# A change to a kernel

A Trainium2 kernel in raw Bass for eight cores. Each change is traced through the code before it is run; then its result is given, and at the end why.

## The inputs

From the reference program:

~~~python
kernel_name = 'mk_conv_attn_hybrid_d2_conv_nchw512_59d656'
~~~

The reference program's inputs, by name, type and shape, before any split over the cores:

~~~text
x: float32 [8, 512, 32, 32]
L0_conv_gn_w: float32 [512]
L0_conv_gn_b: float32 [512]
L0_conv_w_qkv: float32 [1536, 512]
L0_conv_b_qkv: float32 [1536]
L0_conv_w_proj: float32 [512, 512]
L0_conv_b_proj: float32 [512]
L1_attn_W_qkv: float32 [1536, 512]
L1_attn_b_qkv: float32 [1536]
L1_attn_W_out: float32 [512, 512]
L1_attn_b_out: float32 [512]
L1_ffn_qidx: int32 [512, 512]
L1_ffn_scales: float32 [4096]
L1_ffn_W: float32 [512, 512]
~~~

## The kernel

This version passes the check below. Parts that the changes do not touch are left out, as marked.

~~~python
from contextlib import ExitStack
import concourse.bass as bass
import numpy as np
from concourse import mybir
F32 = mybir.dt.float32
F32R = mybir.dt.float32r
I32 = mybir.dt.int32
ALU = mybir.AluOpType
ACT = mybir.ActivationFunctionType
AX_X = mybir.AxisListType.X
CORES = 8
P = 128
C, L = 512, 1024
CH = C // P
HEADS = 8
HD = C // HEADS
PAIRS = HEADS // 2
HALF = 512
SC = L // P
UNITS = PAIRS * SC
# ... lines 21 to 24 left out
HI, LO = 0, 1
ALL_PASSES = (0, 1, 2)
SPLITS = ((HI, HI), (LO, HI), (HI, LO))
Q_SCALE = HD ** -0.5
NF4 = (-1.0, -0.6961928009986877, -0.5250730514526367, -0.39491748809814453, -0.28444138169288635,
       -0.18477343022823334, -0.09105003625154495, 0.0, 0.07958029955625534, 0.16093020141124725,
# ... lines 31 to 93 stand in the diff
            w_kv, w_q, w_out, w_ffn, qidx, scales, b_k1, b_v1, vectors1, consts, out):
    with ExitStack() as ctx:
        def sem(name):
            return ctx.enter_context(nc.semaphore(name))
# ... lines 98 to 100 left out
        def place(name, at, shape, dt=F32):
            size = int(np.prod(shape[1:])) * 4
            assert at * KB + size <= room, (name, at * KB + size, room)
            return nc.alloc_sbuf_tensor_at(name, shape, dt, offset=base + int(at * KB))
# ... lines 105 to 110 left out
        wkv_raw = place("wkv_raw", 32, [P, CH, 2 * C])
# ... lines 112 to 118 left out
        nf4_w = place("nf4_w", 72, [P, CH, C])
# ... lines 120 to 122 left out
        m1 = place("m1", 80, [P, 2, CH, C], F32R)
        scaled = place("scaled", 80, [P, 4, HALF])
# ... lines 125 to 135 stand in the diff
        raw_p = place("raw_p", 160, [P, CH, C])
        raw_qk = place("raw_qk", 176, [P, PAIRS, CH, 2 * P])
        a_sb = place("a_sb", 160, [P, 2, CH, L], F32R)
        a_whole = place("a_whole", 176, [P, CH, L])
# ... lines 140 to 146 stand in the diff
        bv1_rows = place("bv1_rows", 195, [P, C])
        ctx_sb = place("ctx_sb", 197, [P, PAIRS, P])
        k_max_run = place("k_max_run", 199, [P, C])
        bv0_rows = place("bv0_rows", 201, [P, C])
        total = place("total", 201, [P, HALF])
        w_total = [total, place("w_total1", 188, [P, HALF])]
# ... lines 153 to 156 left out
        MEAN_OF, ONES, IDENT = range(3)
        small_at = [205.0]
        def small(name, shape):
            at = small_at[0]
            small_at[0] += -(-int(np.prod(shape[1:])) * 4 // 32) * 32 / KB
            return place(name, at, shape)
        bias0 = small("bias0", [P, 5, CH])
        BQ, BK, BP, GW, GB = range(5)
        bias1 = small("bias1", [P, 2, CH])
        BQ1, BO1 = range(2)
# ... lines 167 to 174 stand in the diff
         k_inv, m_bias, ob) = (small(n, [P, CH]) for n in (
             "g_mean", "dev", "dev2", "spread", "g_var", "g_rstd", "g_scale", "g_tmp", "g_shift", "wl_sum", "wl_mean",
             "wq_sum", "wq_mean", "k_max", "k_inv", "m_bias", "ob"))
        var_eps = small("var_eps", [P, 4, 4])
        rstd = small("rstd", [P, 4, 4])
        vec_split = place("vec_split", small_at[0], [P, 2, 4], F32R)
        s_ps = [ctx.enter_context(nc.psum_tensor(f"scores{h}", [P, L], F32)) for h in range(2)]
        pv_ps = ctx.enter_context(nc.psum_tensor("pv_ps", [P, L], F32))
        fill_ps = [ctx.enter_context(nc.psum_tensor(f"fill{i}", [P, HALF], F32)) for i in range(2)]
        tile_ps = [fill_ps[0][:, :], fill_ps[1][:, :], pv_ps[:, 0:HALF], pv_ps[:, HALF:L]]
# ... lines 185 to 192 left out
        const_loaded, x_loaded, qk_loaded = sem("const_loaded"), [[sem(f"x_loaded{i}{h}") for h in range(2)] for i in range(CH)], [
            sem(f"qk_loaded{i}") for i in range(PAIRS)]
        wv_loaded, bv0_loaded, wp_loaded, const1_loaded = (sem(n) for n in (
            "wv_loaded", "bv0_loaded", "wp_loaded", "const1_loaded"))
        nf4_q_loaded, nf4_scale_loaded, wkv_loaded, rows1_loaded = (sem(n) for n in (
# ... lines 198 to 204 stand in the diff
        qk_hi, qk_split, wv_hi, wv_split, wp_hi, wp_split = (sem(n) for n in (
            "wqk_hi", "wqk_split", "wv_hi", "wv_split", "wp_hi", "wp_split"))
        ready = {k: sem(f"{k}_tile_ready") for k in ("QK", "V", "W")}
        evacuated = {k: sem(f"{k}_tile_evacuated") for k in ("QK", "V", "W")}
# ... lines 209 to 214 stand in the diff
        nf4_lined, nf4_folded, nf4_scaled, nf4_zero_set = (sem(n) for n in ("nf4_lined", "nf4_folded", "nf4_scaled", "nf4_zero_set"))
        w_summed, wkv_hi, wkv_split = (sem(n) for n in ("w_summed", "wkv_hi", "wkv_split"))
        made = {k: sem(f"l1_{k}_made") for k in ("H", "K", "V", "WF", "M", "A", "O", "Y")}
        left = {k: sem(f"l1_{k}_left_psum") for k in ("H", "K", "V", "WF", "M", "A", "O", "Y")}
        t_hi, t_lo, t2_ready, t2_hi, t2_lo = (sem(n) for n in ("t_hi", "t_lo", "t2_ready", "t2_hi", "t2_lo"))
# ... lines 220 to 234 left out
        mb_made, mb_left, ob_made, ob_ready, biased = (sem(n) for n in ("mb_made", "mb_left", "ob_made", "ob_ready", "biased"))
        scaled_ready, stored = sem("scaled_ready"), sem("stored")
        def cols(half):
            return slice(half * HALF, (half + 1) * HALF)
        def tile_count(t):
# ... lines 240 to 256 stand in the diff
            sp.dma_start(gmat[:, :], group_mean).then_inc(const_loaded, 16)
            sp.dma_start(bias0[:, :, :], vectors0).then_inc(const_loaded, 16)
            sp.dma_start(raw_qk[:, 0, :, :], w_qk[:, 0, :, :]).then_inc(qk_loaded[0], 16)
            sp.dma_start(raw_v[:, :, :], w_v).then_inc(wv_loaded, 16)
            sp.dma_start(bv0_rows[:, :], b_v0.partition_broadcast(P)).then_inc(bv0_loaded, 16)
            for pair in range(1, PAIRS):
                sp.dma_start(raw_qk[:, pair, :, :], w_qk[:, pair, :, :]).then_inc(qk_loaded[pair], 16)
            sp.dma_start(cst[:, :, :], consts).then_inc(const1_loaded, 16)
            sp.dma_start(bias1[:, :, :], vectors1).then_inc(const1_loaded, 16)
            sp.wait_ge(xn_hi, 8)
# ... lines 267 to 284 stand in the diff
            sp.wait_ge(nf4_folded, NF4_TOTAL)
            sp.dma_start(bk_rows[:, :], b_k1.partition_broadcast(P)).then_inc(rows1_loaded, 16)
            sp.dma_start(bv1_rows[:, :], b_v1.partition_broadcast(P)).then_inc(rows1_loaded, 16)
            sp.wait_ge(wkv_split, CH)
            sp.dma_start(wffn_raw[:, :, :], w_ffn).then_inc(wffn_loaded, 16)
# ... lines 290 to 300 left out
        def _(pe):
            def split_product(out_ps, stationary, moving, steps=None, before_chunk=None):
                all_steps = [(c, a, m) for c in range(CH) for a, m in SPLITS]
                chunk = None
                for k in steps or range(len(all_steps)):
# ... lines 306 to 309 left out
                    mm = pe.matmul(out_ps, stationary(a, c), moving(m, c), start=(k == 0), stop=(k == len(all_steps) - 1))
                return mm
# ... lines 312 to 320 stand in the diff
                        pe.wait_ge(xn_hi, CH * half + c + 1)
                        if 2 in passes:
                            pe.wait_ge(xn_lo[c % 2], 2 * half + c // 2 + 1)
                if t[0] in "QK":
                    kind, pair, half = t
                    pe.wait_ge(qk_split, 2 * pair + (1 if kind == "Q" else 2))
                    n = 0 if kind == "Q" else P
                    mm = split_product(bank, lambda a, c: wqk[pair][:, a, c, n:n + P],
                                       lambda m, c: xn[:, m, c, cols(half)], steps, lambda c: input_ready(c, half))
                elif t[0] == "V":
                    s = t[1]
                    pe.wait_ge(wv_split, CH)
                    mm = split_product(bank, lambda a, c: xn[:, a, c, s * P:(s + 1) * P], lambda m, c: wv[:, m, c, :], steps,
                                       lambda c: input_ready(c, s // 4))
                else:
                    pe.wait_ge(w_summed, 3 * (t[1] + 1))
                    pe.wait_ge(const1_loaded, 32)
# ... lines 338 to 367 stand in the diff
                if n >= 4:
                    kind, j = MAIN[n - 4]
                    pe.wait_ge(left[kind], j + 1)
                return main_ps[MAIN_BANK[t]]
            def projection(j, chunks):
# ... lines 373 to 382 stand in the diff
                                   lambda m, c: a_sb[:, m, c, cols(half)], [3 * c + n for c in chunks for n in range(3)],
                                   lambda c: pe.wait_ge(a_done, 2 * c + half + 1) if c < CH - 1 else pe.wait_ge(a_last, half + 1))
                if CH - 1 in chunks:
                    mm.then_inc(made["H"], 1)
# ... lines 387 to 391 left out
            for _ in range(WARM_UP):
                pe.matmul(pv_ps[:, HALF:HALF + P], gmat[:, :], gmat[:, :], start=True, stop=True)
            for c in range(CH):
                for passes in ((0, 1), (2,)):
                    for t in PROLOGUE[:2]:
# ... lines 397 to 418 stand in the diff
                    pe.wait_ge(centred, CH * job)
                pe.matmul(rows_ps, cst[:, MEAN_OF, :], totals[job % 2][:, :], start=True, stop=True).then_inc(mean_ready, 1)
            def variance(job):
                pe.wait_ge(sq_total_ready, job + 1)
                for n in range(4):
                    mm = pe.matmul(var_ps[:, job, n:n + 1], totals[job % 2][:, n * P:(n + 1) * P], cst[:, MEAN_OF, 0:1], start=True, stop=True)
# ... lines 425 to 492 left out
            def ffn_out(j, chunks):
# ... lines 494 to 497 left out
                if j < 7:
                    mm = split_product(bank, lambda a, c: wf[:, a, c, o * P:(o + 1) * P], lambda m, c: t2_split[:, m, c, cols(half)],
                                       steps_of(chunks), lambda c: pe.wait_ge(t2_lo, CH * half + c + 1))
                    if CH - 1 in chunks:
                        mm.then_inc(made["Y"], 1)
                else:
                    pe.wait_ge(centred, CH * 4)
                    for ps, part in zip(last_ps, LAST_PARTS):
# ... lines 506 to 515 stand in the diff
            for j in range(4, 8):
                projection(j, FIRST)
                if j == 5:
                    mean(0)
                projection(j, SECOND)
# ... lines 521 to 576 left out
        def _(act):
            def split_qk_weights(pair):
                act.wait_ge(qk_loaded[pair], 16)
                for n, scale in ((0, Q_SCALE), (P, 1.0)):
                    nc.scalar.activation(wqk[pair][:, HI, :, n:n + P], raw_qk[:, pair, :, n:n + P], ACT.Copy, scale=scale)\
                        .then_inc(qk_hi, 1)
            def qk_tile(t):
# ... lines 584 to 603 stand in the diff
                    act.wait_ge(wp_split, CH)
# ... lines 605 to 611 stand in the diff
            def attention_hi_of_raw(pair):
                for half in range(2):
                    act.wait_ge(a_raw, 2 * pair + half + 1)
                    nc.scalar.activation(a_sb[:, HI, pair, cols(half)], a_whole[:, pair, cols(half)], ACT.Copy).then_inc(a_hi, 1)
            split_qk_weights(0)
            act.wait_ge(gn_chain, 10)
            for n in range(8):
                half, c = n // CH, n % CH
                nc.scalar.activation(xn[:, HI, c, cols(half)], x_in[:, c, cols(half)], ACT.Identity, scale=g_scale[:, c:c + 1],
                                     bias=g_shift[:, c:c + 1]).then_inc(xn_hi, 1)
            act.wait_ge(wv_loaded, 16)
            for c in range(0, CH, 2):
                nc.scalar.activation(wv[:, HI, c:c + 2, :], raw_v[:, c:c + 2, :], ACT.Copy).then_inc(wv_hi, 2)
# ... lines 625 to 646 stand in the diff
                for c in W_HI.get(k, ()):
                    act.wait_ge(ready["QK"], 16)
                    act.wait_ge(evacuated["W"], CH + c + 1)
                    nc.scalar.activation(wkv[:, HI, c, :], wkv_raw[:, c, :], ACT.Copy).then_inc(wkv_hi, 1)
            attention_hi(PAIRS - 1)
# ... lines 652 to 715 left out
        def _(dve):
            def split_qk_weights(pair):
                for n in range(2):
                    dve.wait_ge(qk_hi, 2 * pair + n + 1)
                    at = slice(n * P, (n + 1) * P)
                    hi, lo, raw = wqk[pair][:, HI, :, at].bitcast(F32), wqk[pair][:, LO, :, at], raw_qk[:, pair, :, at]
                    nc.vector.scalar_tensor_tensor(out=lo, in0=raw, scalar=(Q_SCALE, 1.0)[n], in1=hi, op0=ALU.mult,
                                                   op1=ALU.subtract).then_inc(qk_split, 1)
# ... lines 724 to 747 stand in the diff
                    if t[0] == "V":
# ... lines 749 to 771 stand in the diff
                        dve.wait_ge(nf4_folded, step - 1)
                    before = nf4_zero[:, 0:1].to_broadcast([P, C]) if j == 0 else upper
                    ins = nc.vector.scalar_tensor_tensor(out=upper, in0=line, scalar=NF4[first], in1=before, op0=ALU.add, op1=ALU.max)
                else:
                    if j > 1:
# ... lines 777 to 797 stand in the diff
            for i in range(CH):
# ... lines 799 to 802 left out
                ins = nc.vector.bn_aggr(mv[:, i, :], st[:, i, :, :])
# ... lines 804 to 823 left out
            for half in range(2):
                for c in range(CH):
                    nc.vector.tensor_scalar(xn_scaled[:, c, cols(half)], x_in[:, c, cols(half)], g_scale[:, c:c + 1],
                                            g_shift[:, c:c + 1], ALU.mult, ALU.add).then_inc(x_scaled, 1)
                    if c % 2 == 1:
                        dve.wait_ge(x_scaled, CH * half + c)
                        dve.wait_ge(xn_hi, CH * half + c)
                        nc.vector.tensor_tensor(xn[:, LO, c - 1, cols(half)], xn_scaled[:, c - 1, cols(half)], xn[:, HI, c - 1, cols(half)].bitcast(F32), ALU.subtract)\
# ... lines 832 to 854 stand in the diff
                nc.vector.tensor_tensor(a_sb[:, LO, PAIRS - 1, cols(half)], pv_ps[:, cols(half)],
                                        a_sb[:, HI, PAIRS - 1, cols(half)].bitcast(F32), ALU.subtract).then_inc(a_last, 1)
# ... lines 857 to 899 left out
                nc.vector.scalar_tensor_tensor(out=ke[:, n, :], in0=main_ps[MAIN_BANK["K", n]], scalar=rstd[:, n // 4, n % 4:n % 4 + 1],
                                               in1=bk_rows[:, :], op0=ALU.mult, op1=ALU.add).then_inc(left["K"], 1)
# ... lines 902 to 1081 left out
        def _(pool):
# ... lines 1083 to 1097 left out
            def attention_lo(pair, half):
                pool.wait_ge(a_hi, 2 * pair + half + 1)
                nc.gpsimd.tensor_tensor(a_sb[:, LO, pair, cols(half)], a_whole[:, pair, cols(half)],
                                        a_sb[:, HI, pair, cols(half)].bitcast(F32), ALU.subtract).then_inc(a_done, 1)
            def nf4_line_of(step):
                c, j = step // PIECES, step % PIECES
                first, slope = NF4_LINES[j][0], NF4_SLOPE[j]
                if NF4_LINES[j] == (6, "A"):
# ... lines 1106 to 1142 stand in the diff
                half, buffer, before = job % 2, totals[job % 2], 4 * (job // 2) + (2 if squares else 0)
                if squares:
# ... lines 1145 to 1194 left out
def kernel(**inputs):
# ... lines 1196 to 1225 left out
        "vectors1": columns(b1[:C], a["L1_attn_b_out"]),
        "consts": np.stack([np.full((P, P), 1 / C, np.float32), np.ones((P, P), np.float32), np.eye(P, dtype=np.float32)], axis=1),
# ... lines 1228 to 1234 stand in the diff
    r = run_bass_kernel_spmd(nc, in_maps, core_ids=list(range(CORES)))
    y = np.stack([r.results[core]["out_0"] for core in range(CORES)])
    return np.ascontiguousarray(y.transpose(0, 2, 1, 3)).reshape(CORES, C, 32, 32)
~~~

## The check

Each version is built for the chip and then run in the instruction-level simulator with its race detector on. The run must end, and the outputs must be finite and agree with the reference within bounds. A version can fail by a data race, a semaphore race, a deadlock, NaN or inf, wrong values, a read of memory that it has not written, or a refusal by the build. The simulator fills memory that was never written with NaN and refuses most reads of bytes that still belong to an earlier tile.

## Change 1, to the kernel above

~~~diff
--- before.py
+++ after.py
@@ -31,63 +31,67 @@
        0.24611230194568634, 0.33791524171829224, 0.44070982933044434, 0.5626170039176941,
        0.7229568362236023, 1.0)
 QK_ORDER = [("K", 0, 0), ("Q", 0, 0), ("Q", 0, 1), ("K", 0, 1)]
-QK_ORDER += [(kind, pair, half) for pair in range(1, PAIRS) for half in range(2) for kind in ("Q", "K")]
+QK_ORDER += [(kind, pair, half) for pair in range(1, PAIRS) for kind in ("Q", "K") for half in range(2)]
 FIRST, SECOND, WHOLE = (0, 1), (2, 3), (0, 1, 2, 3)
+DUOS = UNITS // 2
 PROLOGUE = QK_ORDER[:4] + [("V", 0)]
 FILL = {
-    0: [(("V", 1), WHOLE), (("V", 2), WHOLE)],
-    1: [(("V", 3), WHOLE), (("V", 4), WHOLE)],
-    2: [(("V", 5), WHOLE), (("V", 6), WHOLE)],
-    3: [(("V", 7), WHOLE), (("Q", 1, 0), WHOLE)],
-    4: [(("K", 1, 0), WHOLE)],
-    5: [(("Q", 1, 1), FIRST)],
-    6: [(("Q", 1, 1), SECOND)],
-    7: [(("K", 1, 1), FIRST)],
-    8: [(("K", 1, 1), SECOND)],
+    0: ([("V", 1)], [("V", 2)]),
+    1: ([("Q", 1, 0), ("V", 3)], [("V", 4)]),
+    2: ([("Q", 1, 1), ("V", 5)], [("V", 6)]),
+    3: ([("K", 1, 0), ("V", 7)], []),
 }
-for _n, _tile in enumerate(QK_ORDER[8:]):
-    FILL[9 + 2 * _n] = [(_tile, FIRST)]
-    FILL[10 + 2 * _n] = [(_tile, SECOND)]
-W_MEAN_AT = (25, 26)
-for _half, _k in enumerate(W_MEAN_AT):
-    FILL[_k] = [(("W", _half), WHOLE)]
-FILL_USERS = [(t, n % 4) for n, t in enumerate(PROLOGUE)]
-_full = len(PROLOGUE)
-for _k in sorted(FILL):
-    for _t, _chunks in FILL[_k]:
-        if _t[0] == "W":
-            FILL_USERS.append((_t, 1 - FILL_USERS[-1][1]))
-        elif 0 in _chunks:
-            FILL_USERS.append((_t, _full % 2))
-            _full += 1
-FILL_BANK = dict(FILL_USERS)
-def fill_bank_user_before(tile):
-    n = [t for t, _ in FILL_USERS].index(tile)
-    earlier = [t for t, bank in FILL_USERS[:n] if bank == FILL_BANK[tile]]
+for _n, _tile in enumerate(QK_ORDER[7:]):
+    FILL[4 + _n] = ([_tile], [])
+FILL[13] = ([("W", 0), ("W", 1)], [])
+EARLY_H = {14: [(0, (0, 1))], 15: [(0, (2,)), (1, (0, 1))]}
+def pv_banks(pair):
+    return (0, 1) if pair % 2 == 0 else (2, 3)
+BANK_USERS = list(zip(PROLOGUE, (0, 1, 2, 3, 0)))
+_turn = 0
+for _duo in range(DUOS):
+    _first, _second = FILL.get(_duo, ([], []))
+    for _k in (2 * _duo - 1, 2 * _duo):
+        _pair = max(_k, 0) // SC
+        if _k == 2 * _duo - 1:
+            _free = pv_banks(1 - _pair % 2)
+            if _k % SC == SC - 1:
+                _turn = 1
+            for _tile in _first + _second:
+                BANK_USERS.append((_tile, _free[_turn]))
+                _turn = 1 - _turn
+        if _k >= 0 and _k % SC == 0:
+            for _half in range(2):
+                BANK_USERS.append((("PV", _pair, _half), pv_banks(_pair)[_half]))
+            _turn = 0
+BANK = dict(BANK_USERS)
+def bank_user_before(user):
+    n = [t for t, _ in BANK_USERS].index(user)
+    earlier = [t for t, bank in BANK_USERS[:n] if bank == BANK[user]]
     return earlier[-1] if earlier else None
-def finished(k, place):
-    return [t for t, chunks in FILL.get(k, [])[place:place + 1] if CH - 1 in chunks]
+def tiles_of(kind, duo, place):
+    return [t for t in FILL.get(duo, ([], []))[place] if (t[0] == "V") == (kind == "V") and t[0] != "W"]
 NF4_LINES = ((6, "A"), (8, "B"), (4, "A"), (10, "B"), (2, "A"), (12, "B"), (0, "A"), (14, "B"))
 NF4_SLOT = (None, 3, 0, 1, 2, 0, 1, 2)
 PIECES = len(NF4_LINES)
 NF4_SLOPE = tuple(float(np.float32(NF4[first + 1] - NF4[first])) for first, _ in NF4_LINES)
 NF4_TOTAL = PIECES * CH
-NF4_PER_UNIT, NF4_FIRST_UNIT = 2, 5
+NF4_PER_UNIT, NF4_FIRST_UNIT = 2, 10
 def nf4_steps(k):
     at = (k - NF4_FIRST_UNIT) * NF4_PER_UNIT
     return range(max(at, 0), max(0, min(at + NF4_PER_UNIT, NF4_TOTAL)))
 def nf4_folds(k):
     at = (k - NF4_FIRST_UNIT - 1) * NF4_PER_UNIT - 1
     return range(max(at, 0), max(0, min(at + NF4_PER_UNIT, NF4_TOTAL)))
-W_SUM = {11: [(0, 1)], 13: [(0, 2)], 15: [(0, 3)], 17: [(1, 1)], 19: [(1, 2)], 21: [(1, 3)]}
+W_SUM = {13 + 2 * n: (n // 3, n % 3 + 1) for n in range(6)}
 W_CENTRE = {26: [(0, 0), (0, 1)], 27: [(0, 2), (0, 3)], 28: [(1, 0), (1, 1)], 29: [(1, 2), (1, 3)]}
 W_HI = {29: (0,), 30: (1,), 31: (2, 3)}
-EARLY_H = {29: 0, 30: 1}
 WP_LO = {4 + c: c for c in range(CH)}
 MAIN = ([("H", j) for j in range(8)] + [("K", n) for n in range(SC)] + [("V", n) for n in range(SC)]
         + [("WF", 0), ("WF", 1)] + [("M", p) for p in range(PAIRS)] + [("WF", 2), ("WF", 3)]
         + [("A", c) for c in range(CH)] + [("O", j) for j in range(8)] + [("Y", j) for j in range(8)])
 MAIN_BANK = {t: n % 4 for n, t in enumerate(MAIN)}
+DEEP = 3
 LAST_PARTS = (slice(0, HALF // 2), slice(HALF // 2, HALF))
 WARM_UP = 5
 def program(nc, x, w_qk, w_v, w_proj, b_v0, vectors0, group_mean,
@@ -125,11 +129,12 @@
         diag = place("diag", 92, [P, 2, 4, P], F32R)
         kk = place("kk", 96, [P, 2, 2, L], F32R)
         qq = place("qq", 112, [P, 2, 2, L], F32R)
+        qk_side = {"K": kk, "Q": qq}
         t_split = place("t_split", 96, [P, 2, CH, L], F32R)
         v_sb = place("v_sb", 128, [P, SC, C])
         raw_v = place("raw_v", 128, [P, CH, C])
         tok = place("tok", 128, [P, CH, L])
-        probs = place("probs", 144, [P, 2, 2, L])
+        probs = [place(f"probs{n}", at, [P, 2, L]) for n, at in enumerate((144, 152, 208))]
         ke = place("ke", 144, [P, SC, C])
         a_mat = place("a_mat", 144, [P, 2, CH, C], F32R)
         x_in = place("x_in", 160, [P, CH, L])
@@ -140,7 +145,7 @@
         wffn = place("wffn", 160, [P, 2, CH, C], F32R)
         wlora = place("wlora", 176, [P, 2, CH, C], F32R)
         t2_split = place("t2_split", 160, [P, 2, CH, L], F32R)
-        vs = place("vs", 192, [P, 2, 2 * HD])
+        vs = place("vs", 216, [P, 2, 2, 2 * HD])
         ones = place("ones", 192, [P, P], F32R)
         nf4_line = place("nf4_line", 193, [P, 4, C])
         bk_rows = place("bk_rows", 193, [P, C])
@@ -167,8 +172,11 @@
         bq_scaled = small("bq_scaled", [P, CH])
         neg_half = small("neg_half", [P, CH])
         nf4_zero = small("nf4_zero", [P, 1])
+        nf4_upper = [nf4_line[:, NF4_SLOT[1], :], place("nf4_upper1", 218, [P, C])[:, :]]
         nf4_scale = small("nf4_scale", [P, CH, C // NF4_BLOCK])
-        neg_max, row_sum, inv_sum = (small(n, [P, 2, 2]) for n in ("neg_max", "row_sum", "inv_sum"))
+        neg_max, max_shift, half_weight, row_sum, weighed_sum, factor = (small(n, [P, DEEP, 2, 2]) for n in (
+            "neg_max", "max_shift", "half_weight", "row_sum", "weighed_sum", "factor"))
+        joint_max, sum_both, inv_sum = (small(n, [P, DEEP, 2]) for n in ("joint_max", "sum_both", "inv_sum"))
         st = small("st", [P, CH, 2, 6])
         mv = small("mv", [P, CH, 2])
         (g_mean, dev, dev2, spread, g_var, g_rstd, g_scale, g_tmp, g_shift, wl_sum, wl_mean, wq_sum, wq_mean, k_max,
@@ -198,7 +206,6 @@
             "nf4_q_loaded", "nf4_scale_loaded", "wkv_loaded", "rows1_loaded"))
         res_loaded = [sem(f"res_loaded{i}") for i in range(CH)]
         wq_loaded, wffn_loaded, wo_loaded = sem("wq_loaded"), sem("wffn_loaded"), sem("wo_loaded")
-        k_copied = [sem(f"k_copied{h}") for h in range(2)]
         const_made, stats_done, gn_chain, gn_tile = sem("const_made"), sem("stats_done"), sem("gn_chain"), sem("gn_tile")
         gn_power, x_scaled, xn_hi = sem("gn_power"), sem("x_scaled"), sem("xn_hi")
         xn_lo = [sem("xn_lo_dve"), sem("xn_lo_pool")]
@@ -209,6 +216,8 @@
         qk_tile_hi = sem("qk_tile_hi")
         scores_ready, max_ready, exp_done = ([sem(f"{n}{h}") for h in range(2)] for n in (
             "scores_ready", "max_ready", "exp_done"))
+        max_joined, shift_ready, weight_ready, sums_weighed, sum_ready, factor_ready = (sem(n) for n in (
+            "max_joined", "shift_ready", "weight_ready", "sums_weighed", "sum_ready", "factor_ready"))
         inv_ready, vs_ready, pv_done, a_raw, a_hi, a_done = (sem(n) for n in (
             "inv_ready", "vs_ready", "pv_done", "a_raw", "a_hi", "a_done"))
         a_last = sem("a_last")
@@ -240,17 +249,14 @@
             if t[0] in "QK":
                 return "QK", QK_ORDER.index(t) + 1
             return t[0], t[1] + 1
-        def left_fill_bank(t):
-            kind, n = tile_count(t)
+        def left_bank(user):
+            if user[0] == "PV":
+                return a_raw, 2 * user[1] + user[2] + 1
+            kind, n = tile_count(user)
             return evacuated[kind], n * (CH if kind == "W" else 1)
         block = ctx.enter_context(nc.Block())
         @block.sync
         def _(sp):
-            def copy_k(pair, half):
-                sp.wait_ge(evacuated["QK"], tile_count(("K", pair, half))[1])
-                c = cols(half)
-                sp.dma_start(kk[64:128, 0, :, c].bitcast(F32), kk[0:64, 0, :, c].bitcast(F32)).then_inc(k_copied[half], 16)
-                sp.dma_start(kk[0:64, 1, :, c].bitcast(F32), kk[64:128, 1, :, c].bitcast(F32)).then_inc(k_copied[half], 16)
             for i in range(CH):
                 for half in range(2):
                     sp.dma_start(x_in[:, i, cols(half)], x[:, i, cols(half)]).then_inc(x_loaded[i][half], 16)
@@ -267,18 +273,11 @@
             sp.wait_ge(xn_lo[0], 4)
             sp.wait_ge(xn_lo[1], 4)
             sp.dma_start(raw_p[:, :, :], w_proj).then_inc(wp_loaded, 16)
-            copy_k(0, 0)
-            copy_k(0, 1)
             sp.wait_ge(ready["V"], SC)
             sp.dma_start(nf4_q[:, :, :], qidx).then_inc(nf4_q_loaded, 16)
             sp.dma_start(nf4_scale[:, :, :], scales).then_inc(nf4_scale_loaded, 16)
-            copy_k(1, 0)
-            copy_k(1, 1)
             sp.wait_ge(ready["QK"], 8)
             sp.dma_start(wkv_raw[:, :, :], w_kv).then_inc(wkv_loaded, 16)
-            for pair in range(2, PAIRS):
-                for half in range(2):
-                    copy_k(pair, half)
             sp.wait_ge(ready["QK"], 16)
             for i in range(CH):
                 sp.dma_start(x_res[:, i, :], x[:, i, :]).then_inc(res_loaded[i], 16)
@@ -312,9 +311,9 @@
             def steps_of(chunks, passes=ALL_PASSES):
                 return [len(SPLITS) * c + n for c in chunks for n in passes]
             def fill_tile(t, chunks, passes=ALL_PASSES):
-                bank = tile_ps[FILL_BANK[t]]
-                if 0 in chunks and 0 in passes and (before := fill_bank_user_before(t)):
-                    pe.wait_ge(*left_fill_bank(before))
+                bank = tile_ps[BANK[t]]
+                if 0 in chunks and 0 in passes and (before := bank_user_before(t)):
+                    pe.wait_ge(*left_bank(before))
                 steps = steps_of(chunks, passes)
                 def input_ready(c, half):
                     if t in PROLOGUE:
@@ -338,30 +337,29 @@
                     mm = pe.matmul(bank, cst[:, MEAN_OF, :], w_total[t[1]][:, :], start=True, stop=True)
                 if CH - 1 in chunks and 2 in passes:
                     mm.then_inc(ready[tile_count(t)[0]], 1)
-            def scores(k, h):
+            def scores(k):
                 pair, s = k // SC, k % SC
-                if s == 0 and h == 0:
-                    pe.wait_ge(evacuated["QK"], tile_count(("Q", pair, 1))[1])
-                if s % 4 == 0 and h == 0:
-                    pe.wait_ge(k_copied[s // 4], 32 * (pair + 1))
-                if k > 0:
-                    pe.wait_ge(exp_done[h], k)
+                if s % 4 == 0:
+                    pe.wait_ge(evacuated["QK"], max(tile_count(("Q", pair, 1))[1], tile_count(("K", pair, s // 4))[1]))
                 for half in range(2):
-                    for part in (HI, LO):
-                        mm = pe.matmul(s_ps[h][:, cols(half)], kk[:, h, part, s * P:(s + 1) * P], qq[:, pair % 2, h, cols(half)],
-                                       start=(part == HI), stop=(part == LO))
-                mm.then_inc(scores_ready[h], 1)
+                    if k > 0:
+                        pe.wait_ge(exp_done[half], 2 * k)
+                    for n, (a, m) in enumerate(SPLITS):
+                        for h in range(2):
+                            rows = slice(HD * h, HD * (h + 1))
+                            mm = pe.matmul(s_ps[half][:, cols(h)], kk[rows, pair % 2, a, s * P:(s + 1) * P],
+                                           qq[rows, pair % 2, m, cols(half)], start=(n == 0), stop=(n == len(SPLITS) - 1))
+                    mm.then_inc(scores_ready[half], 1)
             def values(k):
                 pair, s = k // SC, k % SC
-                pe.wait_ge(vs_ready, k + 1)
                 for half in range(2):
-                    if k == 0:
-                        pe.wait_ge(evacuated["QK"], 4)
-                    elif s == 0:
-                        pe.wait_ge(a_raw, 2 * (pair - 1) + half + 1)
+                    bank = pv_banks(pair)[half]
+                    if s == 0:
+                        pe.wait_ge(*left_bank(bank_user_before(("PV", pair, half))))
+                    pe.wait_ge(vs_ready, 2 * k + half + 1)
                     for h in range(2):
-                        mm = pe.matmul(pv_ps[64 * h:64 * h + 64, cols(half)], vs[:, k % 2, h * HD:(h + 1) * HD],
-                                       probs[:, k % 2, h, cols(half)], start=(s == 0), stop=(s == SC - 1))
+                        mm = pe.matmul(tile_ps[bank][64 * h:64 * h + 64, :], vs[:, k % 2, half, h * HD:(h + 1) * HD],
+                                       probs[k % DEEP][:, h, cols(half)], start=(s == 0), stop=(s == SC - 1))
                 mm.then_inc(pv_done, 1)
             def main_bank(t):
                 n = MAIN.index(t)
@@ -373,10 +371,10 @@
                 o, half = j % CH, j // CH
                 if 0 in chunks:
                     if j < 2:
-                        last = [t for t, bank in FILL_USERS if bank == j][-1]
-                        pe.wait_ge(*left_fill_bank(last))
+                        last = [t for t, bank in BANK_USERS if bank == j][-1]
+                        pe.wait_ge(*left_bank(last))
                     elif j < 4:
-                        pe.wait_ge(exp_done[0], UNITS)
+                        pe.wait_ge(exp_done[0], 2 * UNITS)
                     main_bank(("H", j))
                     pe.wait_ge(wp_split, CH)
                 mm = split_product(main_ps[MAIN_BANK["H", j]], lambda a, c: wp[:, a, c, o * P:(o + 1) * P],
@@ -397,22 +395,23 @@
                         fill_tile(t, [c], passes)
             for t in PROLOGUE[2:]:
                 fill_tile(t, WHOLE)
-            for k in range(UNITS):
-                fill = FILL.get(k, [])
-                scores(k, 0)
-                for t, chunks in fill[:1]:
-                    fill_tile(t, chunks)
-                if k in EARLY_H:
-                    projection(0, [EARLY_H[k]])
-                scores(k, 1)
-                if k > 0:
-                    values(k - 1)
-                for t, chunks in fill[1:]:
-                    fill_tile(t, chunks)
+            for duo in range(DUOS):
+                first, second = FILL.get(duo, ([], []))
+                scores(2 * duo)
+                for t in first:
+                    fill_tile(t, WHOLE)
+                for j, chunks in EARLY_H.get(duo, ()):
+                    projection(j, chunks)
+                scores(2 * duo + 1)
+                for t in second:
+                    fill_tile(t, WHOLE)
+                if duo > 0:
+                    values(2 * duo - 1)
+                values(2 * duo)
             def mean(job):
                 pe.wait_ge(total_ready, job + 1)
                 if job == 0:
-                    pe.wait_ge(exp_done[1], UNITS)
+                    pe.wait_ge(exp_done[1], 2 * UNITS)
                 elif job == 2:
                     pe.wait_ge(rows_copied, 2)
                 else:
@@ -506,10 +505,9 @@
                         split_product(ps, lambda a, c: wf[:, a, c, o * P:(o + 1) * P],
                                       lambda m, c: t2_split[:, m, c, cols(half)][:, part]).then_inc(made["Y"], 1)
             early = range(CH - 1)
-            projection(0, [2])
-            projection(1, early)
+            projection(1, [2])
+            projection(2, early)
             values(UNITS - 1)
-            projection(2, early)
             projection(3, early)
             for j in range(4):
                 projection(j, [CH - 1])
@@ -584,20 +582,11 @@
                 kind, pair, half = t
                 n = QK_ORDER.index(t)
                 act.wait_ge(ready["QK"], n + 1)
-                ps = tile_ps[FILL_BANK[t]]
-                if kind == "K":
-                    if pair > 0:
-                        act.wait_ge(scores_ready[1], SC * (pair - 1) + 4 * (half + 1))
-                    dst = [kk[64 * h:64 * h + 64, h, HI, cols(half)] for h in range(2)]
-                    add = [bias0[64 * h:64 * h + 64, BK, pair:pair + 1] for h in range(2)]
-                else:
-                    if pair > 1:
-                        act.wait_ge(scores_ready[1], SC * (pair - 1))
-                    dst = [qq[64 * h:64 * h + 64, pair % 2, h, cols(half)] for h in range(2)]
-                    add = [bq_scaled[64 * h:64 * h + 64, pair:pair + 1] for h in range(2)]
-                for h in range(2):
-                    ins = nc.scalar.activation(dst[h], ps[64 * h:64 * h + 64, :], ACT.Identity, bias=add[h])
-                ins.then_inc(qk_tile_hi, 1)
+                ps = tile_ps[BANK[t]]
+                if pair > 1:
+                    act.wait_ge(scores_ready[-1], SC * (pair - 1))
+                add = bias0[:, BK, pair:pair + 1] if kind == "K" else bq_scaled[:, pair:pair + 1]
+                nc.scalar.activation(qk_side[kind][:, pair % 2, HI, cols(half)], ps, ACT.Identity, bias=add).then_inc(qk_tile_hi, 1)
             def attention_hi(pair):
                 act.wait_ge(pv_done, SC * (pair + 1))
                 if pair == 0:
@@ -605,7 +594,7 @@
                     act.wait_ge(qk_split, 2 * PAIRS)
                 if pair < PAIRS - 1:
                     for half in range(2):
-                        nc.scalar.activation(a_whole[:, pair, cols(half)], pv_ps[:, cols(half)], ACT.Copy).then_inc(a_raw, 1)
+                        nc.scalar.activation(a_whole[:, pair, cols(half)], tile_ps[pv_banks(pair)[half]], ACT.Copy).then_inc(a_raw, 1)
                 else:
                     for half in range(2):
                         nc.scalar.activation(a_sb[:, HI, pair, cols(half)], pv_ps[:, cols(half)], ACT.Copy).then_inc(a_hi, 1)
@@ -625,22 +614,32 @@
             act.wait_ge(const_made, 2)
             for t in PROLOGUE[:4]:
                 qk_tile(t)
+            def exponentials(k, half, h):
+                act.wait_ge(max_ready[half], k + 1)
+                if k >= DEEP:
+                    act.wait_ge(pv_done, k - DEEP + 1)
+                at = k % DEEP
+                nc.scalar.activation(probs[at][:, h, cols(half)], s_ps[half][:, cols(h)], ACT.Exp, bias=neg_max[:, at, half, h:h + 1],
+                                     accum_out=row_sum[:, at, half, h:h + 1]).then_inc(exp_done[half], 1)
+            def half_weights(k):
+                act.wait_ge(shift_ready, k + 1)
+                at = k % DEEP
+                nc.scalar.activation(half_weight[:, at, :, :], max_shift[:, at, :, :], ACT.Exp).then_inc(weight_ready, 1)
             for k in range(UNITS):
-                for h in range(2):
-                    act.wait_ge(max_ready[h], k + 1)
-                    if k >= 2:
-                        act.wait_ge(pv_done, k - 1)
-                    nc.scalar.activation(probs[:, k % 2, h, :], s_ps[h][:, :], ACT.Exp, bias=neg_max[:, k % 2, h:h + 1],
-                                         accum_out=row_sum[:, k % 2, h:h + 1]).then_inc(exp_done[h], 1)
-                    if h == 1 and k % SC == 0 and k > 0:
-                        attention_hi(k // SC - 1)
-                    for t in finished(k, h):
-                        if t[0] in "QK":
-                            qk_tile(t)
+                exponentials(k, 0, 0)
+                exponentials(k, 0, 1)
+                exponentials(k, 1, 0)
+                half_weights(k)
+                exponentials(k, 1, 1)
+                if k % 2 == 0:
+                    for t in tiles_of("QK", k // 2, 0):
+                        qk_tile(t)
                 if k % SC == 1 and k > SC:
+                    attention_hi(k // SC - 1)
+                if k % SC == 2 and k > SC:
                     attention_hi_of_raw(k // SC - 1)
-                if k < 3:
-                    split_qk_weights(k + 1)
+                if k in (0, 2, 4):
+                    split_qk_weights(k // 2 + 1)
                 elif k == 3:
                     act.wait_ge(wp_loaded, 16)
                     nc.scalar.activation(wp[:, HI, :, :], raw_p[:, :, :], ACT.Copy).then_inc(wp_hi, 1)
@@ -724,24 +723,19 @@
             def qk_tile(t):
                 kind, pair, half = t
                 dve.wait_ge(qk_tile_hi, QK_ORDER.index(t) + 1)
-                ps = tile_ps[FILL_BANK[t]]
-                for h in range(2):
-                    rows, other = slice(64 * h, 64 * h + 64), slice(64 - 64 * h, 128 - 64 * h)
-                    if kind == "K":
-                        hi, dst, add = kk[rows, h, HI, cols(half)], kk[rows, h, LO, cols(half)], bias0[rows, BK, pair:pair + 1]
-                    else:
-                        hi, dst = qq[rows, pair % 2, h, cols(half)], qq[other, pair % 2, h, cols(half)]
-                        add = bq_scaled[rows, pair:pair + 1]
-                    ins = nc.vector.scalar_tensor_tensor(out=dst, in0=ps[rows, :], scalar=add, in1=hi.bitcast(F32),
-                                                         op0=ALU.add, op1=ALU.subtract)
-                ins.then_inc(evacuated["QK"], 1)
+                ps = tile_ps[BANK[t]]
+                side = qk_side[kind]
+                add = bias0[:, BK, pair:pair + 1] if kind == "K" else bq_scaled[:, pair:pair + 1]
+                nc.vector.scalar_tensor_tensor(out=side[:, pair % 2, LO, cols(half)], in0=ps, scalar=add,
+                                               in1=side[:, pair % 2, HI, cols(half)].bitcast(F32), op0=ALU.add, op1=ALU.subtract)\
+                    .then_inc(evacuated["QK"], 1)
             def v_tile(t):
                 s = t[1]
                 dve.wait_ge(ready["V"], s + 1)
                 if s == 0:
                     dve.wait_ge(bv0_loaded, 16)
                     dve.wait_ge(wv_split, CH)
-                nc.vector.tensor_tensor(v_sb[:, s, :], tile_ps[FILL_BANK[t]], bv0_rows[:, :], ALU.add)\
+                nc.vector.tensor_tensor(v_sb[:, s, :], tile_ps[BANK[t]], bv0_rows[:, :], ALU.add)\
                     .then_inc(evacuated["V"], 1)
             def evacuate(tiles):
                 for t in tiles:
@@ -749,23 +743,31 @@
                         v_tile(t)
                     elif t[0] in "QK":
                         qk_tile(t)
-            def maximum(k, h):
-                dve.wait_ge(scores_ready[h], k + 1)
-                nc.vector.tensor_reduce(neg_max[:, k % 2, h:h + 1], s_ps[h][:, :], AX_X, ALU.max, negate=True)\
-                    .then_inc(max_ready[h], 1)
+            def maximum(k, half):
+                dve.wait_ge(scores_ready[half], k + 1)
+                nc.vector.tensor_reduce(neg_max[:, k % DEEP, half, :], s_ps[half][:, :].rearrange("p (h n) -> p h n", h=2), AX_X,
+                                        ALU.max, negate=True).then_inc(max_ready[half], 1)
+            def joint_maximum(k):
+                dve.wait_ge(max_ready[0], k + 1)
+                dve.wait_ge(max_ready[1], k + 1)
+                at = k % DEEP
+                nc.vector.tensor_tensor(joint_max[:, at, :], neg_max[:, at, 0, :], neg_max[:, at, 1, :], ALU.min).then_inc(max_joined, 1)
+            def reciprocal_sum(k):
+                dve.wait_ge(sum_ready, k + 1)
+                nc.vector.reciprocal(inv_sum[:, k % DEEP, :], sum_both[:, k % DEEP, :]).then_inc(inv_ready, 1)
             def nf4_fold(step):
                 c, j = step // PIECES, step % PIECES
                 if step == 0:
                     dve.wait_ge(nf4_zero_set, 1)
                 table = nf4_w[:, c, :]
-                upper = nf4_line[:, NF4_SLOT[1], :]
+                upper = nf4_upper[c % 2]
                 if j == PIECES - 1:
                     dve.wait_ge(nf4_folded, step)
                     nc.vector.scalar_tensor_tensor(out=table, in0=table, scalar=0.0, in1=upper, op0=ALU.min, op1=ALU.add)\
                         .then_inc(nf4_folded, 1)
                     return
                 first, part = NF4_LINES[j + 1]
-                line = nf4_line[:, NF4_SLOT[j + 1], :]
+                line = upper if j == 0 else nf4_line[:, NF4_SLOT[j + 1], :]
                 dve.wait_ge(nf4_lined, PIECES * c + j + 2)
                 if part == "B":
                     if j > 0:
@@ -777,21 +779,10 @@
                         dve.wait_ge(nf4_folded, step - 1)
                     ins = nc.vector.scalar_tensor_tensor(out=table, in0=line, scalar=NF4[first], in1=table, op0=ALU.add, op1=ALU.min)
                 ins.then_inc(nf4_folded, 1)
-            def w_sum(half, c):
-                if c == 1:
-                    dve.wait_ge(wkv_loaded, 16)
-                    if half == 0:
-                        dve.wait_ge(evacuated["V"], SC)
-                    else:
-                        dve.wait_ge(qk_split, 2 * PAIRS)
-                else:
-                    dve.wait_ge(w_summed, 3 * half + c - 1)
-                nc.vector.tensor_tensor(w_total[half][:, :], wkv_raw[:, 0, cols(half)] if c == 1 else w_total[half][:, :],
-                                        wkv_raw[:, c, cols(half)], ALU.add).then_inc(w_summed, 1)
             def w_centre(half, c):
                 dve.wait_ge(ready["W"], half + 1)
                 part = wkv_raw[:, c, cols(half)]
-                nc.vector.tensor_tensor(part, part, tile_ps[FILL_BANK["W", half]], ALU.subtract)\
+                nc.vector.tensor_tensor(part, part, tile_ps[BANK["W", half]], ALU.subtract)\
                     .then_inc(evacuated["W"], 1)
             nc.vector.memset(neg_half[:, :], -0.5).then_inc(const_made, 1)
             nc.vector.memset(nf4_zero[:, :], 0.0).then_inc(nf4_zero_set, 1)
@@ -832,23 +823,22 @@
                             .then_inc(xn_lo[0], 1)
             evacuate(PROLOGUE)
             for k in range(UNITS):
+                duo, place = k // 2, k % 2
                 maximum(k, 0)
+                if k > 0:
+                    reciprocal_sum(k - 1)
                 maximum(k, 1)
-                evacuate(finished(k, 0))
+                joint_maximum(k)
+                if place == 1:
+                    evacuate(tiles_of("QK", duo, 0))
+                evacuate(tiles_of("V", duo, place))
                 for step in nf4_folds(k):
                     nf4_fold(step)
-                for half, c in W_SUM.get(k, ()):
-                    w_sum(half, c)
                 for half, c in W_CENTRE.get(k, ()):
                     w_centre(half, c)
-                for h in range(2):
-                    dve.wait_ge(exp_done[h], k + 1)
-                if k >= 2:
-                    dve.wait_ge(vs_ready, k - 1)
-                nc.vector.reciprocal(inv_sum[:, k % 2, :], row_sum[:, k % 2, :]).then_inc(inv_ready, 1)
-                evacuate(finished(k, 1))
-                if k < 3:
-                    split_qk_weights(k + 1)
+                if k in (0, 2, 4):
+                    split_qk_weights(k // 2 + 1)
+            reciprocal_sum(UNITS - 1)
             for half in range(2):
                 dve.wait_ge(a_hi, 2 * (PAIRS - 1) + half + 1)
                 dve.wait_ge(ready["W"], 2)
@@ -1106,37 +1096,72 @@
                     first = 7
                 if step == 0:
                     pool.wait_ge(nf4_q_loaded, 16)
-                if j == 1 and c > 0:
-                    pool.wait_ge(nf4_folded, PIECES * c)
+                if j == 1 and c > 1:
+                    pool.wait_ge(nf4_folded, PIECES * (c - 1))
                 elif 2 <= j <= 4 and c > 0:
                     pool.wait_ge(nf4_folded, PIECES * (c - 1) + j + 3)
                 elif j > 4:
                     pool.wait_ge(nf4_folded, PIECES * c + j - 3)
-                dst = nf4_w[:, c, :] if NF4_SLOT[j] is None else nf4_line[:, NF4_SLOT[j], :]
+                dst = nf4_w[:, c, :] if j == 0 else nf4_upper[c % 2] if j == 1 else nf4_line[:, NF4_SLOT[j], :]
                 nc.gpsimd.tensor_scalar(dst, nf4_q[:, c, :], -float(first), slope, ALU.add, ALU.mult).then_inc(nf4_lined, 1)
             def w_lo(c):
                 pool.wait_ge(wkv_hi, c + 1)
                 nc.gpsimd.tensor_tensor(wkv[:, LO, c, :], wkv_raw[:, c, :], wkv[:, HI, c, :].bitcast(F32), ALU.subtract)\
                     .then_inc(wkv_split, 1)
-            for k in range(UNITS):
-                pair, s = k // SC, k % SC
+            def shifts(k):
+                pool.wait_ge(max_joined, k + 1)
+                at = k % DEEP
+                nc.gpsimd.tensor_tensor(max_shift[:, at, :, :], joint_max[:, at, :].unsqueeze(1).to_broadcast([P, 2, 2]),
+                                        neg_max[:, at, :, :], ALU.subtract).then_inc(shift_ready, 1)
+            def scaled_values(k):
+                pair, s, at = k // SC, k % SC, k % DEEP
+                for half in range(2):
+                    pool.wait_ge(exp_done[half], 2 * k + 2)
+                pool.wait_ge(weight_ready, k + 1)
+                nc.gpsimd.tensor_tensor(weighed_sum[:, at, :, :], half_weight[:, at, :, :], row_sum[:, at, :, :], ALU.mult)\
+                    .then_inc(sums_weighed, 1)
+                pool.wait_ge(sums_weighed, k + 1)
+                nc.gpsimd.tensor_tensor(sum_both[:, at, :], weighed_sum[:, at, 0, :], weighed_sum[:, at, 1, :], ALU.add)\
+                    .then_inc(sum_ready, 1)
                 pool.wait_ge(inv_ready, k + 1)
+                nc.gpsimd.tensor_tensor(factor[:, at, :, :], half_weight[:, at, :, :],
+                                        inv_sum[:, at, :].unsqueeze(1).to_broadcast([P, 2, 2]), ALU.mult).then_inc(factor_ready, 1)
+                pool.wait_ge(factor_ready, k + 1)
                 if pair == 0:
                     pool.wait_ge(evacuated["V"], s + 1)
                 if k >= 2:
                     pool.wait_ge(pv_done, k - 1)
-                nc.gpsimd.tensor_tensor(vs[:, k % 2, :].rearrange("p (h d) -> p h d", h=2),
-                                        v_sb[:, s, pair * P:(pair + 1) * P].rearrange("p (h d) -> p h d", h=2),
-                                        inv_sum[:, k % 2, :].unsqueeze(2).to_broadcast([P, 2, HD]), ALU.mult).then_inc(vs_ready, 1)
+                for half in range(2):
+                    nc.gpsimd.tensor_tensor(vs[:, k % 2, half, :].rearrange("p (h d) -> p h d", h=2),
+                                            v_sb[:, s, pair * P:(pair + 1) * P].rearrange("p (h d) -> p h d", h=2),
+                                            factor[:, at, half, :].unsqueeze(2).to_broadcast([P, 2, HD]), ALU.mult).then_inc(vs_ready, 1)
+            def w_sum(half, c):
+                if c == 1:
+                    pool.wait_ge(wkv_loaded, 16)
+                    if half == 0:
+                        pool.wait_ge(evacuated["V"], SC)
+                    else:
+                        pool.wait_ge(qk_split, 2 * PAIRS)
+                else:
+                    pool.wait_ge(w_summed, 3 * half + c - 1)
+                nc.gpsimd.tensor_tensor(w_total[half][:, :], wkv_raw[:, 0, cols(half)] if c == 1 else w_total[half][:, :],
+                                        wkv_raw[:, c, cols(half)], ALU.add).then_inc(w_summed, 1)
+            for k in range(UNITS):
+                if k > 0:
+                    scaled_values(k - 1)
+                shifts(k)
                 for step in nf4_steps(k):
                     nf4_line_of(step)
+                if k in W_SUM:
+                    w_sum(*W_SUM[k])
                 if k in WP_LO:
                     c = WP_LO[k]
                     pool.wait_ge(wp_hi, 1)
                     nc.gpsimd.tensor_tensor(wp[:, LO, c, :], raw_p[:, c, :], wp[:, HI, c, :].bitcast(F32), ALU.subtract)\
                         .then_inc(wp_split, 1)
-                if k > SC and k % SC in (3, 4):
-                    attention_lo(k // SC - 1, k % SC - 3)
+                if k > SC and k % SC in (4, 6):
+                    attention_lo(k // SC - 1, k % SC // 2 - 2)
+            scaled_values(UNITS - 1)
             for c in range(CH - 1):
                 w_lo(c)
             def add_chunk(job, squares, c):
@@ -1228,7 +1253,7 @@
     }
     shared = {f"in_{k}": np.ascontiguousarray(v) for k, v in shared.items()}
     in_maps = [{"in_x": chunked(images[core]), **shared} for core in range(CORES)]
-    nc = bacc.Bacc("TRN2", target_bir_lowering=False)
+    nc = bacc.Bacc("TRN2", target_bir_lowering=False, dynamic_dma_scratch_size=1024)
     args = [nc.dram_tensor(k, v.shape, mybir.dt.from_np(v.dtype), kind="ExternalInput").ap() for k, v in in_maps[0].items()]
     args.append(nc.dram_tensor("out_0", (P, CH, L), F32, kind="ExternalOutput").ap())
     program(nc, *args)
~~~

### Trace

1. Hunks in order.
- Tables: `QK_ORDER` for pairs 1 to 3 becomes Q,Q,K,K. `FILL` goes per duo. `BANK_USERS` replaces `FILL_USERS` and now includes PV. NF4 starts at unit 10. `W_SUM`, `EARLY_H` and `DEEP` change.
- Memory: `probs` becomes three buffers (144, 152, 208). `vs` moves to 216, `nf4_upper1` is at 218, and small tiles get depth 3.
- Semaphores: `k_copied` goes. `max_joined`, `shift_ready`, `weight_ready`, `sums_weighed`, `sum_ready` and `factor_ready` come.
- SP: K copies removed.
- PE: `scores` with K=64 row tiles, `values` per half, new duo loop, later projections reordered.
- ACT: exponentials per half and head, `half_weights`. DVE: `joint_maximum`, `reciprocal_sum`. Pool: `shifts`, `scaled_values`, `w_sum`.
- Host: DMA scratch 1024.

2. Space. `probs2` takes 208 to 216 KB, `vs` is 2·2·128·4 = 2 KB (216 to 218), and `nf4_upper1` is 2 KB (218 to 220). The small area from 205 KB in bytes: bias0 96, bias1 32, bq_scaled 32, neg_half 32, nf4_zero 32, nf4_scale 128 if the block is 64, six at 64 = 384, three at 32 = 96, st 192, mv 32, seventeen at 32 = 544, var_eps and rstd 128, vec_split 32. The sum is 1760, so it ends at 206.72 KB, below 208. The Trainium skill's SBUF page gives 224 KiB active with 16 KiB for descriptor scratch; the scratch argument shrinks that part. How `room` is formed is left out. 220 KB plus 1 KB fits in 224.

3. Banks by hand. The prologue takes 0,1,2,3,0. Duo 0: `_k=-1`, -1 % 8 = 7, turn 1, so V1→3, V2→2, then PV0→0,1. Duo 1: Q10→2, V3→3, V4→2. Duo 2: Q11→3, V5→2, V6→3. Duo 3: K10→2, V7→3. Duo 4: turn 1, K11→3, PV1→2,3. Duos 5 to 8: Q20→0, Q21→1, K20→0, K21→1, PV2→0,1. Duos 9 to 12: Q30→2, Q31→3, K30→2, K31→3, PV3→2,3. Duo 13: W0→0, W1→1. Issue order matches this list. PV3 lands in `pv_ps`, which `attention_hi(3)` and the last DVE subtraction read.

4. Can a bank wait close a cycle? V4 waits for Q10's evacuation. PE has issued `scores(3)` before V4. ACT handles Q10 at k=2, and DVE at k=3 evacuates QK before V. No cycle. V6 waits for Q11 in the same way at k=5. Q20 in duo 5 waits `a_raw` 1, from ACT at k=9 after `pv_done` 8; values(7) belongs to duo 4. W0 in duo 13 waits `a_raw` 5, from ACT at k=25, needing values(23) of duo 12. `values(8)` waits for K11, evacuated at k=9, whose scores precede it. `values(24)` and K31 at k=25 are alike.

5. Score inputs. scores(8) waits evacuated QK max(6,7)=7; K10 is evacuated at k=7. scores(12) waits 8, done at k=9. scores(24) waits 15, K30 at k=23. Buffer reuse: pair 2 writes slot 0 after `scores_ready[-1]` ≥ 8, all of pair 0. DVE's LO follows through `qk_tile_hi`.

6. Row tiles. Could h=0 and h=1 hit one bank? The PSUM page says different row tiles must not share a bank at once. The output is `s_ps[half][:, cols(h)]`, and each 512-column half is its own 2 KiB bank, so h picks the bank. Stationary and moving both use `kk[rows...]` and `qq[rows...]`, same start. The SPLITS order gives hi·hi + lo·hi + hi·lo. `start` is on n=0 only, per bank. PV heads share a bank on disjoint quadrants.

7. Softmax algebra. `joint_max` = min(-m0,-m1) = -M; `max_shift` = -M + m_half ≤ 0; the weight is e^(m_half-M). The sum of weight·row_sum is the joint denominator, and factor = weight/sum scales V per half. Broadcasts give axes (half, h), matching `neg_max[:, at, half, h]`. Correct and finite.

8. Pipeline progress. values(2d) needs pool `scaled_values(2d)`, pool iteration 2d+1, and `reciprocal_sum(2d)`, DVE iteration 2d+1 after `maximum(2d+1, 0)`. PE has issued scores(2d+1). Pool runs `scaled_values(k-1)` before `shifts(k)`, whose input is `max_joined` k+1. DVE's iteration k needs `sum_ready` k, which pool raises before its inv and PV waits. ACT exponentials of k=2d+1 need `pv_done` 2d-1, values(2d-2), the previous duo. At the end, values(31) waits `vs_ready` 64 from the post-loop calls. Nothing circular appears.

9. Reuse by three. `probs[k%3]` waits `pv_done` k-2, so values(k-3) is over. `row_sum` falls under the same wait, since values(k-3) waited for `vs_ready`. `neg_max` slot k-3: `shifts(k-3)` completes into `half_weights`, then pool's sums, then `sum_ready`, which DVE waited for. `half_weight` readers in pool end before `factor_ready`, waited explicitly. `factor` is rewritten at k after values(k-3) was waited for in `scaled_values(k-1)`. `vs[k%2]` waits `pv_done` k-1.

10. NF4. Pool at k writes steps 2(k-10) and the next; DVE folds 2(k-11)-1 and the next. Step 17 (c=2, j=1) rewrites upper 0 after folded 8, the last reader of c=0. For c=1 upper 1 is fresh. Slots 0 to 2 for c>0 wait 8(c-1)+j+3, fold j+2 done. Step s with j=7 waits for fold s-4, in DVE iteration k, which needs only pool lines from k-1. Fold 31 occurs at k=27. Fold 0 reads `line = upper`, written by step 1, waited with `lined` 2.

11. W sums. Units 13 to 23 on Pool, with `w_summed` between those of one half. `total` over `bv0_rows` waits evacuated V 8, and `w_total1` at 188 over `raw_qk` waits `qk_split` 8. W1 needs 6, complete at 23. All operands are SBUF, so GpSimd can access them.

12. Projections. H0 in duo 14 waits evacuated W 4 (k=27); H1 in duo 15 waits 8 (k=29). H0 chunk 2 waits `a_done` 5, from pool k=28. H2 waits `exp_done[0]` 64. Chunks stay consecutive: 0,1,2 then 3 for each j. `main_ps` is left out.

13. Removed SP copies. `wkv_raw` now waits only `ready["QK"]` 8, and the printed loads keep their PE waits. `nf4_q` waits V 8. Their placements are left out; the printed waits cover PE readers.

14. Weighing. No fault is found. The riskiest new access is `factor`/`vs` reuse at depth, closed by `pool.wait_ge(pv_done, k - 1)`, and the early bank reuse, closed by `left_bank(bank_user_before(...))`. Remaining doubt is the unseen placement and `room` lines. The forecast is a pass.

Verdict before the run: it passes the check (chance of passing: 84 in 100).

### Result

The version passed the check. It also gave the right result on a Trainium2 chip.

## Why change 1 passed

A near version deadlocked:

~~~text
DeadlockException: Deadlock detected!
simulate(): machine quiescent with 49 timeline(s) still parked — deadlock:
  core 0 I-170: parked on SemWait { wait: SyncWait { sync_type: semaphore, id: 144, ant_name: Some("V_tile_ready"), wait_mode: sem_ge_imm, wait_value: Some(8), wait_reg: None }, receive_overhead_ns: 0 }
  core 0 I-2216: parked on SemWait { wait: SyncWait { sync_type: semaphore, id: 143, ant_name: Some("QK_tile_ready"), wait_mode: sem_ge_imm, wait_value: Some(5), wait_reg: None }, receive_overhead_ns: 8 }
[cut]
~~~

From that version to this one:

~~~diff
--- before.py
+++ after.py
@@ -37,8 +37,8 @@
 PROLOGUE = QK_ORDER[:4] + [("V", 0)]
 FILL = {
-    0: ([("Q", 1, 0), ("V", 1)], [("V", 2)]),
-    1: ([("Q", 1, 1), ("V", 3)], [("V", 4)]),
-    2: ([("K", 1, 0), ("V", 5)], [("V", 6)]),
-    3: ([("V", 7)], []),
+    0: ([("V", 1)], [("V", 2)]),
+    1: ([("Q", 1, 0), ("V", 3)], [("V", 4)]),
+    2: ([("Q", 1, 1), ("V", 5)], [("V", 6)]),
+    3: ([("K", 1, 0), ("V", 7)], []),
 }
 for _n, _tile in enumerate(QK_ORDER[7:]):
@@ -173,4 +173,5 @@
         neg_half = small("neg_half", [P, CH])
         nf4_zero = small("nf4_zero", [P, 1])
+        nf4_upper = [nf4_line[:, NF4_SLOT[1], :], place("nf4_upper1", 218, [P, C])[:, :]]
         nf4_scale = small("nf4_scale", [P, CH, C // NF4_BLOCK])
         neg_max, max_shift, half_weight, row_sum, weighed_sum, factor = (small(n, [P, DEEP, 2, 2]) for n in (
@@ -760,5 +761,5 @@
                     dve.wait_ge(nf4_zero_set, 1)
                 table = nf4_w[:, c, :]
-                upper = nf4_line[:, NF4_SLOT[1], :]
+                upper = nf4_upper[c % 2]
                 if j == PIECES - 1:
                     dve.wait_ge(nf4_folded, step)
@@ -767,5 +768,5 @@
                     return
                 first, part = NF4_LINES[j + 1]
-                line = nf4_line[:, NF4_SLOT[j + 1], :]
+                line = upper if j == 0 else nf4_line[:, NF4_SLOT[j + 1], :]
                 dve.wait_ge(nf4_lined, PIECES * c + j + 2)
                 if part == "B":
@@ -1096,11 +1097,11 @@
                 if step == 0:
                     pool.wait_ge(nf4_q_loaded, 16)
-                if j == 1 and c > 0:
-                    pool.wait_ge(nf4_folded, PIECES * c)
+                if j == 1 and c > 1:
+                    pool.wait_ge(nf4_folded, PIECES * (c - 1))
                 elif 2 <= j <= 4 and c > 0:
                     pool.wait_ge(nf4_folded, PIECES * (c - 1) + j + 3)
                 elif j > 4:
                     pool.wait_ge(nf4_folded, PIECES * c + j - 3)
-                dst = nf4_w[:, c, :] if NF4_SLOT[j] is None else nf4_line[:, NF4_SLOT[j], :]
+                dst = nf4_w[:, c, :] if j == 0 else nf4_upper[c % 2] if j == 1 else nf4_line[:, NF4_SLOT[j], :]
                 nc.gpsimd.tensor_scalar(dst, nf4_q[:, c, :], -float(first), slope, ALU.add, ALU.mult).then_inc(nf4_lined, 1)
             def w_lo(c):
~~~

The easiest place to break is ACT's order around `split_qk_weights(1)`. ACT runs it at k=0, after `for t in tiles_of("QK", k // 2, 0): qk_tile(t)`. PE's Q(1,0) waits for `qk_split` 3, which DVE raises only after ACT's `qk_hi` 3.

The near version put `("Q", 1, 0)` in duo 0. ACT at k=0 then waited for `ready["QK"]` 5 before making the weights that this tile needs. The message shows it: I-2216 is parked on `QK_tile_ready` 5, Q(1,0)'s count. PE's park is not in the printed part of the message, but its wait is in the kernel, `pe.wait_ge(qk_split, 2 * pair + (1 if kind == "Q" else 2))`, which is 3 for this tile, so the cycle follows from the code. I-170 at `V_tile_ready` 8 is SP, a consequence.

The passing line `1: ([("Q", 1, 0), ("V", 3)], [("V", 4)])` moves ACT's wait to k=2, after the split. Later pairs split at k=2 and k=4, and Q(2,0) comes in duo 5.

The near version had a second cycle by the code, not run. At k=14 Pool's step 9 waited for `nf4_folded` 8. Fold 7 belongs to DVE's k=15, behind `reciprocal_sum(14)`, whose sum Pool makes in its iteration 15. `nf4_upper[c % 2]` with `c > 1` removes that: the first such wait is step 17 at k=18, on folds made by k=15. The rule is in the code: each engine's program is in order.

The trace in hindsight. The forecast was right, but no step tested the cycle that the near run shows. Steps 4 and 8 followed bank, softmax and `pv_done` waits and ended with "Nothing circular appears"; the statement holds, yet `qk_split` 3 against ACT's order at k=0 was not traced. Step 10 decided the NF4 part: "For c=1 upper 1 is fresh" and step 17's wait on folded 8 are correct.

Step 13 is false at "Their placements are left out": `wkv_raw` is printed at 32 KB; of the two, only `nf4_q`'s is missing. Its "waits only" is also false: SP reaches that load after `ready["V"]` SC and its earlier waits.

Steps 2, 12 and 13 rested on left-out lines (`room`, `main_ps`, `nf4_q`). The result settles that the placements fit and that no wait cycle stops the run.

To carry over. When fill tiles are moved between units, check for each tile that the engine which prepares its weights does so before that same engine waits for the tile. Where a single reused line buffer gets a wait on the consumer, compare the iterations in which the two engines reach it.
